# A change to a kernel

A Trainium2 kernel in Tile for eight cores. Each change is traced through the code before it is run; then its result is given, and at the end why.

## The reference

~~~python
import numpy as np
import jax
import jax.numpy as jnp
def _softmax(x, axis=-1):
    return jax.nn.softmax(x, axis=axis)
def _gelu(x):
    return jax.nn.gelu(x, approximate=True)
def _silu(x):
    return jax.nn.silu(x)
def _sigmoid(x):
    return jax.nn.sigmoid(x)
def _layernorm(x, axis=-1, eps=1e-05):
    m = jnp.mean(x, axis=axis, keepdims=True)
    v = jnp.var(x, axis=axis, keepdims=True)
    return (x - m) / jnp.sqrt(v + eps)
def _scatter_add(tgt, idx, src, axis=0):
    return tgt.at[idx].add(src)
def _segment_sum(src, seg, n):
    return jax.ops.segment_sum(src, seg, n)
kernel_name = 'mk_rec_standalone_d1_rec_r8_61f274'
def setup_float32(seed: int=0):
    np.random.seed(seed)
    _w = jnp.asarray
    def _rec_inputs():
        import jax
        import jax.numpy as jnp
        _rk = jax.random.key(0)
        r_x_emb = -0.000849101 + 1.0004 * jax.random.normal(jax.random.fold_in(_rk, 1), (512, 39, 16), jnp.float32)
        return r_x_emb
    r_x_emb = _rec_inputs()
    def _L0_rec_setup():
        import jax, jax.numpy as jnp
        import numpy as np
        NUM_FIELD = 39
        CIN_SIZE = [128, 128]
        EMBED_DIM = 16
        BATCH = 256
        key = jax.random.key(0)
        k1, k2, k3 = jax.random.split(key, 3)
        x_emb = jax.random.normal(k1, (BATCH, NUM_FIELD, EMBED_DIM), dtype=jnp.float32)
        W0 = jax.random.normal(k2, (CIN_SIZE[0], NUM_FIELD * NUM_FIELD), dtype=jnp.float32) * 0.02
        W1 = jax.random.normal(k3, (CIN_SIZE[1], CIN_SIZE[0] * NUM_FIELD), dtype=jnp.float32) * 0.02
        return {'x_emb': x_emb, 'W0': W0, 'W1': W1}
    _L0_rec_all = _L0_rec_setup()
    _L0_rec_in = {k: v for k, v in _L0_rec_all.items() if k in ('W0', 'W1')}
    del _L0_rec_all
    return {'r_x_emb': r_x_emb, 'L0_rec_W0': _L0_rec_in['W0'], 'L0_rec_W1': _L0_rec_in['W1']}
def reference_float32(r_x_emb, L0_rec_W0, L0_rec_W1):
    import jax
    import jax.numpy as jnp
    def _L0_rec_ref(x_emb, W0, W1):
        import jax, jax.numpy as jnp
        import numpy as np
        NUM_FIELD = 39
        CIN_SIZE = [128, 128]
        EMBED_DIM = 16
        BATCH = 256
        B, F, D = x_emb.shape
        x = x_emb
        outs = []
        for W in (W0, W1):
            last = x.shape[1]
            inter = (x[:, :, None, :] * x_emb[:, None, :, :]).reshape(B, last * F, D)
            x = jnp.einsum('bid,hi->bhd', inter, W)
            outs.append(x.sum(axis=-1))
        return jnp.concatenate(outs, axis=-1)
    y = _L0_rec_ref(r_x_emb, L0_rec_W0, L0_rec_W1)
    return y
_drawn_inputs = setup_float32
def setup_float32(seed=0):
    import zlib
    import numpy as np
    out = dict(_drawn_inputs(seed))
    spreads = {}
    factors = {}
    for name, (base, spread) in spreads.items():
        noise = np.random.default_rng([zlib.crc32(name.encode()), seed]).standard_normal(out[name].shape)
        drawn = base * np.exp(spread * noise) if base else spread * noise
        out[name] = jnp.asarray(drawn.astype(out[name].dtype))
    for name, factor in factors.items():
        out[name] = (out[name] * factor).astype(out[name].dtype)
    return out
def setup_inputs():
    return {k: jnp.asarray(v).astype(jnp.bfloat16) for k, v in setup_float32(0).items()}
def reference(**inputs):
    out = reference_float32(**{k: v.astype(jnp.float32) for k, v in inputs.items()})
    return jax.tree.map(lambda v: v.astype(jnp.bfloat16), out)
~~~

## The kernel

This version passes the check below.

~~~python
import ml_dtypes
import numpy as np
import concourse.bass as bass
from concourse import mybir
M8 = ("core_a", "core_b", "hbm")
F, D, H, BL = 39, 16, 128, 64
NT = 7
def input_shard_spec():
    return {"r_x_emb": (M8, None, None), "L0_rec_W1": (M8, None)}
T_SQ = (1, 2, 3, 4)
CC, CW = 240, 65
def _const_table():
    p = np.arange(128)
    mask = [
        np.repeat(((p[:, None] // D) % n == np.arange(n)[None, :]).astype(np.float32), 40, axis=1) for n in (4, 2)
    ]
    corr = np.zeros((128, len(T_SQ), CW), np.float32)
    for k, t in enumerate(T_SQ):
        for r in range(117):
            i, sh = r % F, 3 * t + r // F
            corr[r, k, i] -= 0.5
            corr[r, k, (i + sh) % F] -= 0.5
    return np.concatenate(mask + [corr.reshape(128, -1)], axis=1).astype(ml_dtypes.bfloat16)
def kernel(tc, ins, outs):
    nc = tc.nc
    bf, f32 = mybir.dt.bfloat16, mybir.dt.float32
    mult, add = mybir.AluOpType.mult, mybir.AluOpType.add
    ACTF = mybir.ActivationFunctionType
    ET = mybir.EngineType
    x, w0, w1 = ins["r_x_emb"], ins["L0_rec_W0"], ins["L0_rec_W1"]
    out = outs[0]
    tab_np = _const_table()
    NCT = tab_np.shape[1]
    table = nc.inline_tensor(tab_np, name="ctable")
    with (
        tc.sbuf_pool(name="sb", bufs=1) as sb,
        tc.psum_pool(name="pacc", bufs=2) as pacc,
        tc.psum_pool(name="pb", bufs=5) as pb,
        tc.psum_pool(name="pm", bufs=1) as pm,
    ):
        xT = sb.tile([117, 512], bf, name="xT")
        A = [sb.tile([128, 512], bf, name=f"A{h}") for h in range(2)]
        Bd = {t: sb.tile([117, 512], bf, name=f"Bd{t}") for t in (5, 6)}
        ct = sb.tile([128, NCT], bf, name="ct")
        w0f = sb.tile([128, 58 * F], bf, name="w0f")
        w0T = sb.tile([117, NT, H], bf, name="w0T")
        w1s = sb.tile([128, 16 * F], bf, name="w1s")
        w1a = sb.tile([128, 8, 16 * F], bf, name="w1a")
        P = sb.tile([117, NT, BL * D], bf, name="P")
        xg = sb.tile([128, 8, 40], bf, name="xg")
        Xb2 = sb.tile([128, 5, 2, 40], bf, name="Xb2")
        Xb4 = sb.tile([128, 3, 4, 40], bf, name="Xb4")
        x1T = sb.tile([128, 8, H], bf, name="x1T")
        Gs = sb.tile([128, 40, BL], bf, name="Gs")
        opU = [sb.tile([64, H], f32, name=f"opU{k}") for k in range(3)]
        ob0 = [sb.tile([32, H], bf, name=f"ob0{h}") for h in range(2)]
        ob1 = [sb.tile([32, H], bf, name=f"ob1{h}") for h in range(2)]
        oall = sb.tile([64, 8, 2 * H], bf, name="oall")
        fence = sb.tile([1, 1], bf, name="fence")
        warm = sb.tile([128, 512], bf, name="warm")
        cyc = sb.tile([128, 58], bf, name="cyc")
        selB = sb.tile([128, 20, F], bf, name="selB")
        selS = sb.tile([128, 12, F], bf, name="selS")
        selA = sb.tile([117, 4, F], bf, name="selA")
        idt = sb.tile([128, 128], bf, name="idt")
        we2 = sb.tile([128, 19, 37], bf, name="we2")
        Dw = sb.tile([128, 21, F], bf, name="Dw")
        ident = idt[:]
        def free_ap(base, dims):
            return bass.AP(base.tensor, base.offset, [list(base.ap[0])] + dims)
        def sel(lo, hi, t):
            if t in T_SQ:
                return selS[lo:hi, 3 * t - 3 : 3 * t, :].rearrange("p r i -> p (r i)")
            n = 2 if t == 6 else 3
            return selB[lo:hi, 3 * t : 3 * t + n, :].rearrange("p r i -> p (r i)")
        ROWS = {0: (0, 64), 1: (64, 117), None: (0, 117)}
        xv = x[:, :, :].rearrange("b i d -> i b d")
        nc.sync.dma_start(out=xT[78:117, :].rearrange("i (b d) -> i b d", d=D), in_=xv[:, 0:32, :])
        for lo, hi in ((20 * F, F * F), (0, 20 * F)):
            nc.sync.dma_start(out=w0f[:, lo:hi], in_=w0[:, lo:hi])
        for lo, hi in ((0, F), (F, 59), (59, 2 * F), (2 * F, 3 * F)):
            nc.sync.dma_start(
                out=A[1][lo:hi, :].rearrange("i (b d) -> i b d", d=D),
                in_=xv[lo % F : lo % F + hi - lo, 32:64, :],
            )
        nc.sync.dma_start(
            out=w1s[:].rearrange("i (h j) -> i h j", j=F),
            in_=w1[:, :].rearrange("h (i j) -> i h j", j=F),
        )
        for lo, hi in ((0, 48), (48, 96), (96, 128)):
            nc.sync.dma_start(out=ct[lo:hi, :], in_=table[lo:hi, :])
        for r in range(2):
            nc.sync.dma_start(out=Bd[6][r * F : r * F + F, :], in_=A[1][18 + r : 18 + r + F, :])
        nc.sync.dma_start(out=Bd[5][2 * F : 3 * F, :], in_=A[1][F + 17 : 2 * F + 17, :])
        with tc.manual_schedule(engines={ET.PE, ET.Activation, ET.DVE, ET.Pool}):
            nc.gpsimd.memset(cyc[:], 0.0)
            for lo, hi, k in ((0, F, 0), (0, F, -39), (64, 117, 14), (64, 117, -25)):
                nc.gpsimd.affine_select(
                    out=cyc[lo:hi, :], in_=cyc[lo:hi, :], compare_op=mybir.AluOpType.not_equal, fill=1.0,
                    base=k, pattern=[[1, 58]], channel_multiplier=-1,
                )
            nc.gpsimd.memset(cyc[64:78, :], 0.0)
            nc.gpsimd.memset(idt[:], 0.0)
            nc.gpsimd.affine_select(
                out=idt[:], in_=idt[:], compare_op=mybir.AluOpType.not_equal, fill=1.0,
                base=0, pattern=[[1, 128]], channel_multiplier=-1,
            )
            nc.vector.memset(warm[:], 0.0)
            nc.vector.memset(xT[0:78, :], 0.0)
            nc.vector.memset(Dw[:, 20, :], 0.0)
            nc.vector.memset(xg[:, :, F : F + 1], 1.0)
            nc.vector.tensor_copy(selA[:], free_ap(cyc[0:117, :], [[0, 4], [1, F]]))
            nc.vector.tensor_tensor(
                selS[:], free_ap(cyc[:, 3:], [[1, 12], [1, F]]), free_ap(cyc[:, :], [[0, 12], [1, F]]), op=add
            )
            nc.vector.tensor_copy(selB[:], free_ap(cyc[:, :], [[1, 20], [1, F]]))
            with tc.collective(
                replica_groups=[list(range(8))], shared_outs=[w1a[:], oall[:]], sems=3
            ) as cc:
                s_w1, s_a, s_b = cc.sems
                pw = pm.tile([128, 512], f32, name="pw", tag="m")
                def dummy(n, cols=128):
                    for _ in range(n):
                        nc.tensor.matmul(pw[:, 0:cols], warm[:, 0:128], warm[:, 0:cols], start=True, stop=True)
                def mk_B(t, h, rt, pool=pb, tag="b"):
                    m = 78 if t == 6 else 117
                    ps = pool.tile([128, 512], f32, name="psB", tag=tag)
                    lo, hi = ROWS[rt]
                    src = A[h] if rt is not None else xT
                    nc.tensor.matmul(ps[0:m, :], sel(lo, hi, t), src[lo:hi, :], start=True, stop=True)
                    return ps
                def prod(ps, t, h):
                    m = 78 if t == 6 else 117
                    dst = P[0:m, t, h * 512 : h * 512 + 512]
                    if t in T_SQ:
                        nc.scalar.activation(dst, ps[0:m, :], ACTF.Square, scale=0.5**0.5)
                    else:
                        nc.vector.tensor_tensor(dst, ps[0:m, :], A[h][0:m, :], op=mult)
                def mk_x1(t, h, acc, first=False, last=False, gs=range(4)):
                    m = 78 if t == 6 else 117
                    n = 4 // len(acc)
                    for g in gs:
                        nc.tensor.matmul(
                            acc[g // n][:, (g % n) * H : (g % n) * H + H],
                            P[0:m, t, h * 512 + g * 128 : h * 512 + g * 128 + 128],
                            w0T[0:m, t, :],
                            start=(first and g % n == 0),
                            stop=last,
                            skip_group_check=True,
                        )
                def mk_xg():
                    for g in range(8):
                        nc.tensor.matmul(
                            px[:, g * F : g * F + F], A[g // 4][0:F, (g % 4) * 128 : (g % 4) * 128 + 128],
                            idt[0:F, 0:F], start=False, stop=True, skip_group_check=True,
                        )
                def mk_Xbd(dst, g0, ng, c0, n):
                    nc.gpsimd.tensor_tensor(
                        dst[:],
                        free_ap(xg[:, g0 : g0 + ng, :], [[40, ng], [0, n], [1, 40]]),
                        free_ap(ct[:, c0:], [[0, ng], [40, n], [1, 40]]),
                        op=mult,
                    )
                def mk_G(gs, Xb, n, pools=(pb,) * 4, banks=None):
                    nr, w = 8 // n, 16 * n
                    pss = banks or [
                        pl.tile([128, 512], f32, name="psG", tag="b" if pl is pb else "m") for pl in pools[:nr]
                    ]
                    for k, g in enumerate(gs):
                        for rt in range(nr):
                            rows = slice(w * rt, w * rt + w)
                            nc.tensor.matmul(
                                pss[rt][:, k * 40 * n : (k + 1) * 40 * n],
                                x1T[rows, g, :],
                                Xb[rows, g if g < 5 else g - 5, :, :].rearrange("p b j -> p (b j)"),
                                start=True,
                                stop=True,
                            )
                    return pss
                def ev_G(pss, gs, n, rts=None):
                    nr, ng = len(pss), len(gs)
                    for rt in rts or range(nr):
                        src = pss[rt][:, 0 : ng * n * 40].rearrange("p (g b j) -> p g b j", g=ng, j=40)
                        dst = (
                            Gs[:, :, 8 * gs[0] : 8 * gs[0] + 8 * ng]
                            .rearrange("p j (g r b) -> p g r b j", g=ng, r=nr)[:, :, rt, :, :]
                        )
                        if rt % 2 == 0:
                            nc.scalar.copy(dst, src)
                        else:
                            nc.vector.tensor_copy(dst, src)
                dummy(40, 16)
                dummy(2, 512)
                psA = [pacc.tile([128, 512], f32, name="psA", tag="acc") for _ in range(2)]
                selA128 = selA[:].rearrange("p r i -> p (r i)")[:, 0:128]
                for q in range(2):
                    nc.tensor.matmul(
                        psA[q][:, 0:256], selA128, xT[:, q * 256 : q * 256 + 256], start=True, stop=True
                    )
                nc.scalar.copy(A[0][:, 0:256], psA[0][:, 0:256])
                nc.vector.tensor_copy(A[0][:, 256:512], psA[1][:, 0:256])
                b1 = mk_B(1, 0, None)
                b2 = mk_B(2, 0, None)
                w0v = w0f[:, 0 : F * F].rearrange("p (a b) -> p a b", a=F)
                nc.gpsimd.tensor_copy(we2[:, :, 0:18], w0v[:, 20:39, 21:39])
                SR = 11
                def rect(eng, lo, hi):
                    eng.tensor_tensor(
                        Dw[:, lo:hi, 0:20],
                        free_ap(w0f[:, lo:], [[1, hi - lo], [40, 20]]),
                        free_ap(w0f[:, F * lo :], [[F, hi - lo], [40, 20]]),
                        op=add,
                    )
                rect(nc.gpsimd, SR, 20)
                nc.gpsimd.tensor_copy(Dw[:, 0, :], w0f[:, 0 : F * F : F + 1])
                prod(b1, 1, 0)
                prod(b2, 2, 0)
                nc.vector.tensor_copy(we2[:, :, 18:37], w0v[:, 20:39, 0:19])
                nc.vector.tensor_copy(
                    w0f[:, F * F :].rearrange("p (a b) -> p a b", a=19)[:, :, 20:39], w0v[:, 0:19, 20:39]
                )
                rect(nc.vector, 1, SR)
                b3 = mk_B(3, 0, 1)
                b0 = mk_B(0, 0, 0)
                prod(b3, 3, 0)
                b4 = mk_B(4, 0, 1)
                b5 = mk_B(5, 0, 0)
                prod(b4, 4, 0)
                nc.vector.tensor_tensor(
                    Dw[:, 1:20, 20:39],
                    free_ap(we2[:, :, :].rearrange("p a b -> p (a b)"), [[1, 19], [38, 19]]),
                    free_ap(w0f[:, 800 + F :], [[F, 19], [40, 19]]),
                    op=add,
                )
                prod(b0, 0, 0)
                prod(b5, 5, 0)
                pw0 = pacc.tile([117, 6, H], bf, name="pw0", tag="acc")
                px = pm.tile([128, 512], f32, name="px", tag="m")
                Dwf = Dw[:].rearrange("p s i -> p (s i)")
                for t in range(1, NT):
                    nc.tensor.transpose(pw0[:, t - 1, :], Dwf[:, 117 * t : 117 * t + 117], ident)
                nc.tensor.matmul(px[:, 384:512], Dwf[:, 0:128], ident, start=True, stop=False, skip_group_check=True)
                b6 = mk_B(6, 0, 1)
                b1 = mk_B(1, 1, 0)
                for lo in (1, 4):
                    nc.scalar.copy(w0T[:, lo : lo + 3, :], pw0[:, lo - 1 : lo + 2, :])
                for r in range(2):
                    nc.gpsimd.dma_start(out=Bd[5][r * F : r * F + F, :], in_=A[1][15 + r : 15 + r + F, :])
                prod(b6, 6, 0)
                mk_xg()
                b0 = mk_B(0, 1, 0)
                b2 = mk_B(2, 1, 1)
                nc.vector.tensor_copy(xg[:, :, 0:F], px[:, 0 : 8 * F].rearrange("p (g j) -> p g j", j=F))
                prod(b0, 0, 1)
                b4 = mk_B(4, 1, 1, pacc, "acc")
                b3 = mk_B(3, 1, 0)
                prod(b4, 4, 1)
                prod(b1, 1, 1)
                nc.gpsimd.tensor_copy(fence[:], P[0:1, 6, 0:1])
                cc.remote_dma_broadcast_einops(w1a[:], w1s[:], remote_sem=s_w1, repeat="R p f -> S p R f")
                cc.wait_inc(s_w1, 16, acquire=[w1a[:]])
                acc0 = [pacc.tile([128, 512], f32, name="acc0", tag="acc")]
                mk_x1(1, 0, acc0, first=True)
                for t in (2, 3):
                    mk_x1(t, 0, acc0)
                for k, t in enumerate(T_SQ):
                    nc.tensor.matmul(
                        px[0:CW, 384:512], ct[0:117, CC + CW * k : CC + CW * k + CW], w0T[:, t, :],
                        start=False, stop=(t == T_SQ[-1]), skip_group_check=True,
                    )
                prod(b2, 2, 1)
                prod(b3, 3, 1)
                mk_Xbd(Xb2, 0, 5, 160, 2)
                mk_Xbd(Xb4, 5, 3, 0, 4)
                nc.vector.tensor_copy(w0T[:, 0, :], px[0:117, 384:512])
                prod(Bd[6], 6, 1)
                for lo in (512, 768):
                    nc.vector.tensor_tensor(
                        P[:, 5, lo : lo + 256], Bd[5][:, lo - 512 : lo - 256], A[1][0:117, lo - 512 : lo - 256], op=mult
                    )
                for t in (4, 5, 6):
                    mk_x1(t, 0, acc0)
                mk_x1(0, 0, acc0, last=True)
                nc.scalar.copy(x1T[:, 0:4, :], acc0[0][:].rearrange("p (g h) -> p g h", g=4))
                acc1 = [
                    pacc.tile([128, 512], f32, name="acc1", tag="acc"),
                    pm.tile([128, 512], f32, name="acc2", tag="m"),
                    pacc.tile([128, 512], f32, name="acc3", tag="acc"),
                ]
                ORDER = (1, 0, 2, 4, 6, 3, 5)
                def x1_group(g, ks=range(NT)):
                    for k in ks:
                        mk_x1(ORDER[k], 1, acc1, first=(k == 0), last=(k == 6), gs=(g,))
                x1_group(0, range(5))
                x1_group(1, range(1))
                x1_group(0, range(5, NT))
                x1_group(1, range(1, NT))
                nc.vector.tensor_copy(x1T[:, 4, :], acc1[0][:, 0:H])
                nc.scalar.copy(x1T[:, 5, :], acc1[1][:, 0:H])
                acc1.append(pacc.tile([128, 512], f32, name="acc4", tag="acc"))
                gh0 = mk_G(range(5), Xb2, 2)
                ev_G(gh0, range(5), 2)
                x1_group(2)
                nc.scalar.copy(x1T[:, 6, :], acc1[2][:, 0:H])
                ps7 = [acc1[3], pb.tile([128, 512], f32, name="acc5", tag="b")]
                for q in range(2):
                    for k in range(NT):
                        m = 78 if ORDER[k] == 6 else 117
                        nc.tensor.matmul(
                            ps7[q][:, 0:64], P[0:m, ORDER[k], 896:1024], w0T[0:m, ORDER[k], 64 * q : 64 * q + 64],
                            start=(k == 0), stop=(k == NT - 1),
                        )
                    nc.scalar.copy(x1T[:, 7, 64 * q : 64 * q + 64], ps7[q][:, 0:64])
                ev_G(mk_G((5,), Xb4, 4, (pm, pb)), (5,), 4)
                g7 = [pb.tile([128, 512], f32, name="psG", tag="b") for _ in range(2)]
                wv = w1a[:].rearrange("i r (h j) -> i (r h) j", j=F)
                QS = (64, 58)
                NU = ((19, 19), (16, 16))
                lowA = pacc.tile([64, 512], f32, name="po0", tag="acc")
                upA = pb.tile([128, 512], f32, name="po1", tag="b")
                pf = [pb.tile([128, 512], f32, name=f"pf{h}", tag="b") for h in range(2)]
                lowB = [
                    pm.tile([64, 512], f32, name="po2", tag="m"),
                    pb.tile([64, 512], f32, name="po4", tag="b"),
                ]
                upB = [
                    pacc.tile([128, 512], f32, name="po3", tag="acc"),
                    pb.tile([128, 512], f32, name="po5", tag="b"),
                ]
                def po(h, upper, q):
                    return (upB[q] if upper else lowB[q]) if h else (upA if upper else lowA)
                def mk_out0(h):
                    nc.tensor.matmul(pf[h][64 + 32 * h : 96 + 32 * h, 0:H], Gs[:, F, 32 * h : 32 * h + 32], ident,
                                     start=True, stop=True, tile_position=(0, 64 + 32 * h))
                def cols(h, q):
                    return (QS[h], H) if q else (0, QS[h])
                def mk_out(h, q, j):
                    nu = NU[h][q]
                    upper = int(j < nu)
                    c, (lo, hi) = 2 * upper + q, cols(h, q)
                    nc.tensor.matmul(
                        po(h, upper, q)[32 * c : 32 * c + 32, 0 : hi - lo],
                        Gs[:, j, 32 * h : 32 * h + 32], wv[:, lo:hi, j],
                        start=j in (0, nu), stop=j in (nu - 1, F - 1), tile_position=(0, 32 * c),
                    )
                def up_half(h, q, k):
                    lo, hi = cols(h, q)
                    n = 64 if h == 0 else 32
                    nc.scalar.copy(
                        opU[k][32 * q : 32 * q + n, 0 : hi - lo], po(h, 1, q)[64 + 32 * q : 64 + 32 * q + n, 0 : hi - lo]
                    )
                def add_half(h, q, k):
                    lo, hi = cols(h, q)
                    rows = slice(32 * q, 32 * q + 32)
                    nc.vector.tensor_tensor(
                        ob1[h][:, lo:hi], po(h, 0, q)[rows, 0 : hi - lo], opU[k][rows, 0 : hi - lo], op=add
                    )
                def send(dst, src, sem):
                    cc.remote_dma_broadcast_einops(dst, src, remote_sem=sem, repeat="R p f -> S p R f")
                ev_G(mk_G((6, 7), Xb4, 4, banks=g7), (6, 7), 4)
                streams = []
                for upper in range(2):
                    for q in range(2):
                        items = []
                        for h in range(2):
                            n = cols(h, q)[1] - cols(h, q)[0]
                            js = range(NU[h][q]) if upper else range(NU[h][q], F)
                            items += [(h, n, (mk_out, h, q, j)) for j in js]
                            if upper and h == 0:
                                items.insert(len(items) - (0 if q else 8), (q, H, (mk_out0, q)))
                        streams.append(items)
                GATE = 20.5 * 64
                order = []
                for c, items in enumerate(streams):
                    at = 0
                    for h, n, op in items:
                        at = max(at, GATE * h)
                        order.append((at, len(order), op))
                        at += n
                for _, _, (f, *a) in sorted(order, key=lambda o: o[:2]):
                    f(*a)
                for h in range(2):
                    nc.scalar.copy(ob0[h][:], pf[h][64 + 32 * h : 96 + 32 * h, 0:H])
                    if h == 0:
                        up_half(0, 0, 0)
                        send(oall[0:32, :, 0:H], ob0[0][:], s_a)
                        for q in range(2):
                            add_half(0, q, 0)
                        send(oall[0:32, :, H:], ob1[0][:], s_a)
                    else:
                        send(oall[32:64, :, 0:H], ob0[1][:], s_b)
                for q in range(2):
                    up_half(1, q, 1 + q)
                for q in range(2):
                    lo, hi = cols(1, q)
                    add_half(1, q, 1 + q)
                    send(oall[32:64, :, H + lo : H + hi], ob1[1][:, lo:hi], s_b)
                cc.wait_inc(s_a, 32, acquire=[oall[0:32]])
                cc.wait_inc(s_b, 48, acquire=[oall[32:64]])
        ov = out[:, :].rearrange("(r k b) f -> k b r f", r=8, k=2)
        for h in range(2):
            nc.sync.dma_start(out=ov[h], in_=oall[32 * h : 32 * h + 32])
~~~

## The check

Each version is built for the chip and then run in the instruction-level simulator with its race detector on. The run must end, and the outputs must be finite and agree with the reference within bounds. A version can fail by a data race, a semaphore race, a deadlock, NaN or inf, wrong values, a read of memory that it has not written, or a refusal by the build. The simulator fills memory that was never written with NaN and refuses most reads of bytes that still belong to an earlier tile. Tile gives a tile its slot at its first write; tiles of one tag take their slots in the order in which the code first writes them, while other ready work may be reordered; a deadlock over slots is found when the kernel is built.

## Change 1, to the kernel above

~~~diff
--- before.py
+++ after.py
@@ -152,7 +152,7 @@
                     for g in range(8):
                         nc.tensor.matmul(
                             px[:, g * F : g * F + F], A[g // 4][0:F, (g % 4) * 128 : (g % 4) * 128 + 128],
-                            idt[0:F, 0:F], start=False, stop=True, skip_group_check=True,
+                            idt[0:F, 0:F], start=(g == 0), stop=True, skip_group_check=True,
                         )
                 def mk_Xbd(dst, g0, ng, c0, n):
                     nc.gpsimd.tensor_tensor(
@@ -234,20 +234,25 @@
                 )
                 prod(b0, 0, 0)
                 prod(b5, 5, 0)
-                pw0 = pacc.tile([117, 6, H], bf, name="pw0", tag="acc")
+                pw0 = pacc.tile([117, 6, 64], bf, name="pw0", tag="acc")
                 px = pm.tile([128, 512], f32, name="px", tag="m")
+                pw1 = px[0:117, 320:512].bitcast(bf).rearrange("p (t h) -> p t h", t=6)
                 Dwf = Dw[:].rearrange("p s i -> p (s i)")
                 for t in range(1, NT):
-                    nc.tensor.transpose(pw0[:, t - 1, :], Dwf[:, 117 * t : 117 * t + 117], ident)
-                nc.tensor.matmul(px[:, 384:512], Dwf[:, 0:128], ident, start=True, stop=False, skip_group_check=True)
+                    for q, dst in enumerate((pw0[:], pw1)):
+                        rows = slice(64 * q, 64 * q + 64)
+                        nc.tensor.transpose(
+                            dst[:, t - 1, :], Dwf[rows, 117 * t : 117 * t + 117], idt[rows, rows]
+                        )
                 b6 = mk_B(6, 0, 1)
                 b1 = mk_B(1, 1, 0)
-                for lo in (1, 4):
-                    nc.scalar.copy(w0T[:, lo : lo + 3, :], pw0[:, lo - 1 : lo + 2, :])
+                nc.scalar.copy(w0T[:, 1:NT, 0:64], pw0[:])
                 for r in range(2):
                     nc.gpsimd.dma_start(out=Bd[5][r * F : r * F + F, :], in_=A[1][15 + r : 15 + r + F, :])
                 prod(b6, 6, 0)
                 mk_xg()
+                for lo in (1, 4):
+                    nc.scalar.copy(w0T[:, lo : lo + 3, 64:128], pw1[:, lo - 1 : lo + 2, :])
                 b0 = mk_B(0, 1, 0)
                 b2 = mk_B(2, 1, 1)
                 nc.vector.tensor_copy(xg[:, :, 0:F], px[:, 0 : 8 * F].rearrange("p (g j) -> p g j", j=F))
@@ -263,6 +268,7 @@
                 mk_x1(1, 0, acc0, first=True)
                 for t in (2, 3):
                     mk_x1(t, 0, acc0)
+                nc.tensor.matmul(px[:, 384:512], Dwf[:, 0:128], ident, start=True, stop=False, skip_group_check=True)
                 for k, t in enumerate(T_SQ):
                     nc.tensor.matmul(
                         px[0:CW, 384:512], ct[0:117, CC + CW * k : CC + CW * k + CW], w0T[:, t, :],
~~~

### Trace

1. Hunks in order.
 - `mk_xg`: the flag becomes `start=(g == 0)`, on bank `px`, columns 0:312.
 - `pw0` shrinks to `[117, 6, 64]` bf16 (tag "acc"). `pw1` is a bf16 view of `px[0:117, 320:512]` (tag "m").
 - Six transposes become twelve, each over 64 partitions: q=0 into `pw0`, q=1 into `pw1`. The identity is `idt[rows, rows]`.
 - The `px[:, 384:512]` matmul leaves this place.
 - The two ACT copies into `w0T` become one copy of the low half from `pw0`, plus two copies of the high half from `pw1` placed after `mk_xg()`.
 - The `px[:, 384:512]` matmul reappears after `mk_x1` for t = 1, 2, 3, before the `ct` correction matmuls.

2. Shapes of the view. 512−320 = 192 fp32 columns are 384 bf16, and 6·64 = 384, so `rearrange("p (t h) -> p t h", t=6)` gives h = 64. `mk_xg` ends at column 8·39 = 312, below 320, so the two regions share no byte. The view starts at byte 1280 and is 768 bytes long, ending exactly at the bank's 2048. `pw0` needs 768 bytes in a bank it already owned. No pool gains a bank.

3. Transpose operands and values.
 - t=1, q=0: input `Dwf[0:64, 117:234]`, identity `idt[0:64, 0:64]`, output `pw0[:, 0, :]` of [117, 64].
 - t=1, q=1: input `Dwf[64:128, 117:234]`, identity `idt[64:128, 64:128]`, output `pw1[:, 0, :]`.
 - t=3 reads columns 351:468. t=6 reads 702:819, and 21·39 = 819 is the end of `Dw`; slot 20 is set by `nc.vector.memset(Dw[:, 20, :], 0.0)`.

 The diagonal block at 64:128 has ones on its own diagonal, since the `affine_select` with `channel_multiplier=-1` fills where column equals partition. Both operands start at partition 64, a legal row position, and the output starts at partition 0. The q=1 output holds h = 64..127, which goes to `w0T[:, lo : lo + 3, 64:128]`; the q=0 output goes to `w0T[:, 1:NT, 0:64]`. Together they cover t = 1..6 and all 128 columns.

4. Do the two-byte transposes land where named? The Trainium skill's PSUM page says such a transpose writes pairs as aligned words, correct for unit step, even runs and a 4-byte start. The runs here are 64 elements and the starts are multiples of 128 bytes from 0 or from 1280. Each element lands at its own address. These transposes also clear the bank's bits but leave other data alone.

5. Does `start=True` at g=0 of `mk_xg` destroy `pw1`, which is not yet copied out? It clears bits over the bank, not bytes, and writes only columns 0:39. For g=1 the columns 39:78 have clear bits, so `start=False` overwrites; g=4 (156:195) and g=7 (273:312) do the same. M is 128, so all four quadrants were cleared by g=0. The sums are right and `pw1` keeps its data. The new flag is also what makes the first group independent of whatever bits the warm-up matmuls in the former `pw` left.

6. The moved matmul. `px[:, 384:512]` with `start=True, stop=False` now overwrites columns holding `pw1` for t−1 = 2..5 (bf16 offsets 128 and up).
 - Readers of those columns: the two ACT copies after `mk_xg()`, earlier in program order, so a write-after-read edge on `px` is recorded if the bitcast view still refers to that tile. The printed lines do not show the method's body; a view of a slice of the same tile is the plain reading.
 - Data also orders it in part: `mk_x1(1, 0, acc0, first=True)` reads `w0T[:, 1, :]`, written by the lo=1 copy, and `mk_x1(2..3)` the same. The lo=4 copy is needed only by t = 4, 5 and 6, after this matmul, so the tracked edge carries that one.
 - The clearing of bits does not harm `xg`: its data is read by DVE before this matmul through the same tile's tracking.

 The correction matmuls then run for `T_SQ` with `start=False` on `px[0:65, 384:512]`, right after the start, with all bits of those columns set by an M=128 write. They accumulate as required. The final read `px[0:117, 384:512]` into `w0T[:, 0, :]` comes after them.

7. Is there a row-tile conflict on PE? Writes from different row tiles of one mode into the same quadrant of one bank must not overlap in time. The q=0 transposes (rows 0..63) go only to `pw0`'s bank and the q=1 ones (rows 64..127) only to `px`'s bank, so adjacent pairs never meet. The next writer to `px` is `mk_xg`, K=39 in the lower rows, while the last q=1 transpose used the upper rows. Between them stand `b6 = mk_B(6, 0, 1)` on rows 64:117 and `b1 = mk_B(1, 1, 0)` on rows 0:64, each of 512 columns. The first queues behind the transpose on the same rows. The second shares rows with `mk_xg`, so g=0 must follow its 512 columns. The TensorE page gives matmuls starting and completing in program order, and a drain near 128 cycles. The last transpose has drained well before g=0 writes. A detector that ignored intervening matmuls could still object, which leaves some doubt.

8. ACT against DVE on `px`. The `pw1` copies by ACT and the `xg` copy by DVE read the same bank, and two readers on one bank collide. Both go through one tile, and same-bank pairs on different engines within a tensor are serialised. ACT also reads after `mk_xg` has written that bank, in code order.

9. Slots and deadlock. The "acc" order is psA, psA, pw0, b4, acc0, unchanged. `acc0` reuses `pw0`'s slot, freed by the single ACT copy, which waits only for transposes. "m" order is pw, px, acc2; `px`'s first write is now the q=1 transpose at t=1, still after `pw`'s last. ACT queue: `pw0` copy, then `pw1` copies waiting on `mk_xg`. PE reaches `mk_xg` after `b6` and `b1`, whose "b" slots need the prods of the earlier `b2` and `b3`, both earlier on ACT. The moved matmul waits for the DVE `xg` copy, which stands after `prod(b6, 6, 0)` and needs finished PE work and the ACT copies from `pw1`. No cycle forms.

10. Never-written memory. `pw1` reads cover 117 partitions, all written by the transposes. Rows 117:128 of columns 320:384 are never written and never read. `mk_x1` at t = 1..6 reads `w0T` only after both halves are copied. `w0T[:, 0, :]` keeps its single writer.

11. Weighing. No fault was found in values, bits, slots or operand legality. The riskiest new access is the `start=True` matmul over `px[:, 384:512]` against the lo=4 copy out of `pw1`, closed by tile tracking of `nc.scalar.copy(w0T[:, lo : lo + 3, 64:128], pw1[:, lo - 1 : lo + 2, :])`, which stands earlier in the code. Behind it ranks the row-tile change in `px`, closed by the two intervening `mk_B` matmuls. The forecast is that the version should pass; if not, a PSUM conflict is the likeliest cause.

Verdict before the run: it passes the check (chance of passing: 75 in 100).

### Result

The version failed with a data race.

~~~text
concourse.bass_interp.WorkerRaceCondition: Worker process crashed during simulation: 1 (exit code 1), 2 (exit code 1), 3 (exit code 1), 4 (exit code 1), 5 (exit code 1), 6 (exit code 1), 7 (exit code 1), 8 (exit code 1)
Worker 1 raised bass_rust.PsumBankConflict: PSUM bank conflict (core 0): PE WRITE(px_258) and the earlier PE WRITE(px_258) both use PSUM bank 7, partitions 0-31, and nothing orders them: the earlier instruction is PE instruction #124 and engine PE is only synchronized with PE instructions through #94. PSUM collision: two Tensor Engine matmuls from different row tiles (stationary operands at SBUF partitions 64 and 0, tiling mode 64x128) write the same PSUM bank quadrant (partitions 0-116 and 0-127) without ordering. The PE array runs different row tiles of one tiling mode concurrently; on trn2  [cut]
Prior Instruction I-270 :  PE Matmult out=[dt.bfloat16@px_258_set+960:[[1024, 117], [1, 64]]] in=[dt.bfloat16@idt_136_set+8256:[[128, 64], [1, 64]], dt.bfloat16@Dw_138_set+53118:[[819, 64], [1, 117]]] start_tensor_calc=True stop_tensor_calc=True is_transpose=True tile_size=(64, 128) tile_position=(64, 0) ldweights=False  update:S[PE_88]++1 layer=timed_kernel
Current Instruction I-279 :  PE Matmult out=[dt.float32@px_258_set:[[512, 128], [1, 39]]] in=[dt.bfloat16@idt_136_set:[[128, 39], [1, 39]], dt.bfloat16@A0_107_set:[[512, 39], [1, 128]]] start_tensor_calc=True stop_tensor_calc=True tile_size=(64, 128) tile_position=(0, 0) ldweights=False  layer=timed_kernel
Prior Instruction Traceback:
File "kernel.py", line 244, in kernel
nc.tensor.transpose(
Current Instruction Traceback:
File "kernel.py", line 253, in kernel
~~~

## Trying a fix

The message pairs PE #124 (I-270) with I-279 in bank 7. I-270 writes bf16 element 960 of `px`: the view starts at 640, so (960 − 640)/64 = 5, the q=1 transpose of t=6, at row tile 64. I-279 is `mk_xg`'s g=0 matmul, at row tile 0. Both use mode 64x128; PE is synchronized only through #94. The split into `rows` and the view `pw1` set this off, since K was 128 before. Step 7 named the pair but trusted the intervening `mk_B` matmuls, which supply no completion wait. A repair can supply one. The ACT copies from `pw1` wait for the transposes, and Tile serializes ACT and PE in one bank, so placing them before `mk_xg()` supplies it and keeps the split. The other `px` matmuls have K above 64.

~~~diff
--- before.py
+++ after.py
@@ -251,7 +251,7 @@
                     nc.gpsimd.dma_start(out=Bd[5][r * F : r * F + F, :], in_=A[1][15 + r : 15 + r + F, :])
                 prod(b6, 6, 0)
-                mk_xg()
                 for lo in (1, 4):
                     nc.scalar.copy(w0T[:, lo : lo + 3, 64:128], pw1[:, lo - 1 : lo + 2, :])
+                mk_xg()
                 b0 = mk_B(0, 1, 0)
                 b2 = mk_B(2, 1, 1)
~~~

`mk_xg` must now wait for the lo=4 copy on ACT, which waits for the q=1 transpose of t=6, so the two row tiles are ordered by semaphores. The order within each engine stays the same. The copies wait for no later PE work, so no cycle arises, and no slot is added. The remaining risk is that the byte-disjoint copy and matmul get no edge through the bitcast view, or that a hidden fault shows. Chance of passing: 88 in 100.

The patched version passed the check.

The run confirms that putting the `pw1` copies before `mk_xg()` orders the two row tiles, and that nothing hidden behind the first message fails the check; the version was not run on a chip. It cures the fault and keeps the split. It gives up the chance for `mk_xg` to run before the high half is copied out: all eight of its matmuls now stand behind ACT reads, though only completion of the transposes was required.

## Why change 1 failed

The Trainium skill's PSUM page says that different row tiles may not access one bank at the same time and that software must order them; the detector does not take queue order as that order. Before the change, the earlier writer of the bank was the full 128-row matmul, no row tile of the 64-row mode.

Whether a chip would be harmed is unclear. `mk_B(6, 0, 1)` and `mk_B(1, 1, 0)`, 512 columns each, stand between. The skill's TensorE page has matmuls start and complete in program order, so overlap is unlikely there, but the PSUM page's rule calls for software ordering.

The trace in hindsight. Step 7 went wrong. It found the right pair and stated the right rule, then rested on "The last transpose has drained well before g=0 writes." That is a timing estimate used as an order. Its last sentence named the objection that the detector raised, but only as some doubt. The printed lines were enough: `rows = slice(64 * q, 64 * q + 64)` at q=1 against `[0:F, ...]` in `mk_xg`, both into `px`, with the ACT copies that wait for the transposes placed only after `mk_xg()`.

Step 7's "adjacent pairs never meet" holds, but only among the transposes. Step 11 repeats the error where it calls the row-tile change "closed by the two intervening `mk_B` matmuls".

Step 5 also overstates: the `start=(g == 0)` flag is not the only thing that frees the group from old bits, because the two-byte transposes into `px` already clear them, as step 4 itself said.

To carry over. When a change splits a PE operation by partition halves and puts one half in a shared PSUM bank, list the row tile of every other matmul writing that bank; two different row tiles of one mode that write the same quadrant of it need a wait or an explicit drain between them, and intervening matmuls on other banks do not count as one for the checker.
